# A change to a kernel

A Trainium2 kernel in raw Bass. Each change is traced through the code before it is run; then its result is given, and at the end why.

## The inputs

From the reference program:

~~~python
kernel_name = 'mk_adj_preln_d1_adj_r2_9495a3'
_drawn_inputs = setup_inputs
def setup_inputs(seed: int=0):
    np.random.seed(seed)
    _w = jnp.asarray
    def _rec_inputs():
        import jax
        import jax.numpy as jnp
        _gk = jax.random.key(seed)
        x = 7.22e-05 + 1 * jax.random.normal(jax.random.fold_in(_gk, 1), (8, 1024, 512), jnp.float32)
        _w = (1.0 + jnp.arange(1024, dtype=jnp.float32)) ** (-0.5)
        _w = _w / _w.mean()
        _pij = jnp.clip(0.00195312 * _w[:, None] * _w[None, :], 0.0, 1.0)
        _a = jax.random.uniform(jax.random.fold_in(_gk, 2), (8, 1024, 1024)) < _pij
        _a = jnp.logical_or(_a, jnp.eye(1024, dtype=bool))
        adj = _a.astype(jnp.int32)
        return (x, adj)
    x, adj = _rec_inputs()
    def _L0_gnn_setup():
        import jax, jax.numpy as jnp
        import numpy as np
        import math
        D_MODEL = 512
        N_HEADS = 16
        D_HEAD = D_MODEL // N_HEADS
        B, S = (4, 1024)
        key = jax.random.key(seed)
        ks = jax.random.split(key, 10)
        x = jax.random.normal(ks[0], (B, S, D_MODEL), dtype=jnp.float32)
        mask = jax.random.randint(ks[1], (B, S, S), 0, 2, dtype=jnp.int32)
        eye = jnp.eye(S, dtype=jnp.int32)[None]
        mask = jnp.maximum(mask, eye)
        std = 1.0 / math.sqrt(D_MODEL)
        Wq = jax.random.normal(ks[2], (D_MODEL, D_MODEL), dtype=jnp.float32) * std
        Wk = jax.random.normal(ks[3], (D_MODEL, D_MODEL), dtype=jnp.float32) * std
        Wv = jax.random.normal(ks[4], (D_MODEL, D_MODEL), dtype=jnp.float32) * std
        Wo = jax.random.normal(ks[5], (D_MODEL, D_MODEL), dtype=jnp.float32) * std
        bq = jnp.zeros((D_MODEL,), dtype=jnp.float32)
        bk = jnp.zeros((D_MODEL,), dtype=jnp.float32)
        bv = jnp.zeros((D_MODEL,), dtype=jnp.float32)
        bo = jnp.zeros((D_MODEL,), dtype=jnp.float32)
        return {'x': x, 'mask': mask, 'Wq': Wq, 'bq': bq, 'Wk': Wk, 'bk': bk, 'Wv': Wv, 'bv': bv, 'Wo': Wo, 'bo': bo}
    _L0_gnn_all = _L0_gnn_setup()
    _L0_gnn_in = {k: v for k, v in _L0_gnn_all.items() if k in ('Wq', 'bq', 'Wk', 'bk', 'Wv', 'bv', 'Wo', 'bo')}
    del _L0_gnn_all
    return {'x': x, 'adj': adj, 'L0_gnn_Wq': _L0_gnn_in['Wq'], 'L0_gnn_bq': _L0_gnn_in['bq'], 'L0_gnn_Wk': _L0_gnn_in['Wk'], 'L0_gnn_bk': _L0_gnn_in['bk'], 'L0_gnn_Wv': _L0_gnn_in['Wv'], 'L0_gnn_bv': _L0_gnn_in['bv'], 'L0_gnn_Wo': _L0_gnn_in['Wo'], 'L0_gnn_bo': _L0_gnn_in['bo']}
def setup_inputs(seed=0):
    import zlib
    import numpy as np
    out = dict(_drawn_inputs(seed))
    spreads = {'L0_gnn_bq': (0.0, 0.692),
     'L0_gnn_bk': (0.0, 0.8),
     'L0_gnn_bv': (0.0, 0.1),
     'L0_gnn_bo': (0.0, 0.1)}
    factors = {}
    for name, (base, spread) in spreads.items():
        noise = np.random.default_rng([zlib.crc32(name.encode()), seed]).standard_normal(out[name].shape)
        drawn = base * np.exp(spread * noise) if base else spread * noise
        out[name] = jnp.asarray(drawn.astype(out[name].dtype))
    for name, factor in factors.items():
        out[name] = (out[name] * factor).astype(out[name].dtype)
    return out
~~~

## The kernel

This version passes the check below. Parts that the changes do not touch are left out, as marked.

~~~python
import concourse.bass as bass
from concourse import mybir
from contextlib import ExitStack
B, S, D, H, P = 8, 1024, 512, 16, 128
DH = D // H
DC = D // P
QT = S // P
HG = P // DH
SCALE = float(DH) ** -0.5
EPS = 1e-5
MASKED = -1e30
F32 = mybir.dt.float32
# ... lines 13 to 16 left out
def general_attention(nc, flag, x, adj, Wq, bq, Wk, bk, Wv, bv, Wo, bo, ident, out, scratch):
    qT_s, kT_s, v_s, o_s = scratch
    ctx = ExitStack()
    with ctx:
        def sb(name, shape, dt=F32):
            return ctx.enter_context(nc.sbuf_tensor("g_" + name, shape, dt))
        def sem(name):
            return ctx.enter_context(nc.semaphore("g_" + name))
        w = [sb(n, [P, DC, D]) for n in ("wq", "wk", "wv", "wo")]
        bqk = [sb(n, [P, DC]) for n in ("bq", "bk")]
        bv_row, bo_row = sb("bv_row", [P, D]), sb("bo_row", [P, D])
        idt = sb("ident", [P, P])
# ... lines 29 to 37 left out
        bias = sb("bias", [P, QT, S])
# ... lines 39 to 48 left out
        ps = ctx.enter_context(nc.psum_tensor("g_ps", [P, 8, 512], F32))
# ... lines 50 to 57 left out
        gap = sb("gap", [P, 1])
# ... lines 59 to 70 left out
        x_t = x.rearrange("b (t p) d -> (b t) p d", p=P)
# ... lines 72 to 81 left out
        def _(sp):
# ... lines 83 to 117 left out
        def _(dve):
# ... lines 119 to 168 left out
        def _(act):
# ... lines 170 to 185 left out
        def _(pe):
# ... lines 187 to 229 left out
HALF = 512
UNITS = D // P
SWEEPS = S // HALF
PAIRS = HG // 2
TILES = SWEEPS * QT * PAIRS
SWEEP = QT * PAIRS
UP = 64.0
STACKED = 16 * 2 * P // DH
RING_KT = 4
# ... lines 239 to 244 left out
BIG = 1e30
PROJ = [("q", 0), ("q", 1), ("k", 0), ("k", 1), ("v", 0), ("v", 1)]
NORMS = ("n", 0)
PIECES = {"q": 12, "k": 12, "y": 12, "v": 48, "t": 4, "n": 16}
# ... lines 249 to 251 left out
SUMMED = {1: 0, 2: 2, 3: 4, 5: 6, 6: 8}
SUMS = 10
# ... lines 254 to 278 left out
]
STATS_AT = {(1, 15): 0, (1, 18): 1, (1, 21): 2, (1, 23): 3, (1, 26): 4, (1, 27): 5, (1, 28): 6, (1, 30): 7}
MEANS_AT, RSTD_AT, SHIFT_AT = (1, 31), (2, 1), (2, 5)
# ... lines 282 to 290 stand in the diff
    return {at: (*chunk, a, z) for at, a, z in zip(slots, cuts, cuts[1:]) if a < z}
def chunk_plan():
    plan = {}
    for b in range(B):
        for up in range(UNITS):
# ... lines 296 to 302 left out
PLAN = chunk_plan()
SEQUENCE = [c[:4] for at in sorted(PLAN) for c in PLAN[at] if c[5] == PIECES[c[2]]]
ENDS = {c[:4]: at for at in PLAN for c in PLAN[at] if c[5] == PIECES[c[2]]}
def after_products(lag):
    table = {}
    for c in SEQUENCE:
        if c[2:] in lag[c[1]]:
# ... lines 310 to 319 stand in the diff
    return count(kinds, PRO_CHUNKS) + sum(c[2] in kinds for c in SEQUENCE[:SEQUENCE.index(chunk)])
def two_before(chunk):
    i = SEQUENCE.index(chunk)
    return SEQUENCE[i - 2] if i >= 2 else None
def fast_attention(nc, x, adjT, Wq, bq, Wk, bk, Wv, bv, Wo, bo, ident, headones, out, parts, flag):
    ctx = ExitStack()
    with ctx:
        def sb(name, shape, dt=F32):
            return ctx.enter_context(nc.sbuf_tensor(name, shape, dt))
        def sem(name):
            return ctx.enter_context(nc.semaphore(name))
# ... lines 331 to 333 left out
        b_in = sb("b_in", [P, 3, DC])
        b_up = sb("b_up", [P, 3, DC])
        bo_row = sb("bo_row", [P, D])
        idt = sb("idt", [P, P])
        head1 = sb("head1", [P, HG], BF16)
# ... lines 339 to 341 left out
        gap = sb("gap", [P, 1])
# ... lines 343 to 351 left out
        part = {c: sb(f"{c}_part", [P, 2, S], F16) for c in "qk"}
        squares = sb("squares", [P, 2, S], BF16)
        norms = sb("norms", [P, 2 * QT * HG])
        stack = {c: sb(f"{c}_stack", [P, 2, HG, S], F16) for c in "qk"}
        v_sb = sb("v_sb", [P, 2, QT, P])
        ring = sb("ring", [P, RING_KT * PAIRS, 2 * HALF])
        acc = sb("acc", [P, 2, PAIRS, 2 * HALF])
        o_raw = sb("o_raw", [P, S])
# ... lines 360 to 379 stand in the diff
        stored = [sem(f"stored_{k}") for k in range(X_SLOTS)]
        x_t = x.rearrange("b (t p) d -> b t p d", p=P)
# ... lines 382 to 386 left out
        def slot_of(kt, pair):
            return kt % RING_KT * PAIRS + pair
# ... lines 389 to 395 stand in the diff
            return acc[:, t // 4, t // 2 % 2, t % 2 * D:(t % 2 + 1) * D]
        def unit_no(b, up):
            return b * UNITS + up
# ... lines 399 to 406 left out
        def _(sp):
            def load_x(b, t):
                sp.dma_start(x_in[:, t % X_SLOTS, :], x_rows[bass.ds((b + 1) * QT + (t - QT), 1)].rearrange("a p d -> p (a d)"))\
                    .then_inc(x_loaded[t % X_SLOTS], 16)
# ... lines 411 to 417 stand in the diff
                                     parts[kind][:, hl, :].rearrange("(h p) n -> p h n", h=HG)).then_inc(s["stack_loaded"], 16)
            def load_edges(g, i):
# ... lines 420 to 455 stand in the diff
                    for j in range(TILES):
                        G = U * TILES + j
                        for g, _, kind, t in [c for c in LOW_AT.get(G - 1, ()) if c[2] == "y"]:
# ... lines 459 to 461 left out
                        for c in [c for c in HIGH_AT.get(G - 1, ()) if c[2] in "qk"]:
                            if c[3] == 1:
                                sp.wait_ge(s["high_ready"], chunk_no(SPLIT, c) + 1)
                                store_part(c[2], 0)
                        for c in [c for c in LOW_AT.get(G - 1, ()) if c[2] in "qk"]:
                            if c[3] == 1:
                                sp.wait_ge(s["low_ready"], chunk_no(SPLIT, c) + 1)
# ... lines 469 to 472 left out
                        for g, _, kind, t in [c for c in LOW_AT.get(G - 3, ()) if c[2] == "y"]:
# ... lines 474 to 476 left out
                            elif not last:
                                load_x(g + 1, t + X_SLOTS - QT)
                        for g, u, kind, t in [c for c in LOW_AT.get(G - 3, ()) if c[2] in "qk"]:
# ... lines 480 to 486 stand in the diff
                        if last:
                            continue
                        if up == 1 and first and j < X_SLOTS:
# ... lines 490 to 494 left out
                        for c in [c for c in SEQUENCE if c[2] == "t" and ENDS[c] == G - 1]:
                            g, _, _, t = c
# ... lines 497 to 505 stand in the diff
                                    load_edges(b + 1, i + EDGE_SLOTS)
            graph(0, True, False)
# ... lines 508 to 510 left out
            for half in range(2):
                sp.wait_ge(s["den_done"], len(TERMS) * B * UNITS * SWEEPS)
                sp.dma_start(acc[:, half].rearrange("p a (c d) -> p (a c) d", d=D),
                             x_t[B - 1, QT // 2 * half:QT // 2 * (half + 1)].rearrange("t p d -> p t d")).then_inc(x_last_loaded[half], 16)
# ... lines 515 to 520 left out
        def _(pe):
            def bank_free(chunk):
                kind = chunk[2]
                if kind in SPLIT:
                    pe.wait_ge(s["low_ready"], chunk_no(SPLIT, chunk) + 1)
                elif kind == "v":
                    pe.wait_ge(s["v_ready"], chunk_no("v", chunk) + 1)
                elif kind == "y":
                    pe.wait_ge(s["y_ready"], chunk_no("y", chunk) + 1)
                else:
                    pe.wait_ge(s["norms_ready"], chunk_no("n", chunk) + 1)
            def chunk(b, up, kind, t, piece, to):
                U = unit_no(b, up)
                this = (b, up, kind, t)
                if piece == 0:
                    if kind == "q" and up == UNITS - 1:
                        pe.wait_ge(s["low_ready"], chunk_no(SPLIT, next(c for c in SEQUENCE if c[2] == "t" and c[0] == b and c[3] == t * QT // 2 + QT // 2 - 1)) + 1)
# ... lines 538 to 549 stand in the diff
            def products(kind, t, hg, piece, to, bank, tile):
                cols = slice(hg * P, (hg + 1) * P)
                for m in range(piece, to):
                    if kind == "t":
                        i = nc.tensor.transpose(bank[:, m * P:(m + 1) * P], tile[:, m * P:(m + 1) * P], idt[:])
                    elif kind in "qk":
                        k, c = divmod(m, DC)
                        w, h = ((w_hi, hT_hi), (w_hi, hT_lo), (w_lo, hT_hi))[k]
                        i = nc.tensor.matmul(bank, w[WQ if kind == "q" else WK][:, c, cols], h[:, c, t * HALF:(t + 1) * HALF],
                                             start=m == 0, stop=m == 3 * DC - 1)
                    elif kind == "v":
                        tt, km = divmod(m, 3 * DC)
                        k, c = divmod(km, DC)
                        w, h = ((w_hi, hT_hi), (w_lo, hT_hi), (w_hi, hT_lo))[k]
                        tok = slice((t * QT // 2 + tt) * P, (t * QT // 2 + tt + 1) * P)
                        i = nc.tensor.matmul(bank[:, tt * P:(tt + 1) * P], h[:, c, tok], w[WV][:, c, cols], start=km == 0, stop=km == 3 * DC - 1)
                    elif kind == "n":
                        jj, tt = divmod(m, QT)
                        i = nc.tensor.matmul(bank[:, m * HG:(m + 1) * HG], squares[:, jj, tt * P:(tt + 1) * P], head1[:], start=True, stop=True)
                    else:
                        k, c = divmod(m, DC)
                        w, o = ((w_hi, oT_hi), (w_lo, oT_hi), (w_hi, oT_lo))[k]
                        i = nc.tensor.matmul(bank, o[:, c, t * P:(t + 1) * P], w[WO][:, c, :], start=m == 0, stop=m == 3 * DC - 1)
                return i
            def scores(U, up, j):
# ... lines 575 to 582 stand in the diff
                    h = 2 * pair + hh
                    i = nc.tensor.matmul(ps_s(j)[:, hh, :], stack["k"][:, up % 2, h, kt * P:(kt + 1) * P],
                                         stack["q"][:, up % 2, h, half * HALF:(half + 1) * HALF], start=True, stop=True)
                i.then_inc(s["score_ready"], 1)
            def weighted(U, up, half, kt, very_first):
                V = U * SWEEPS + half
                if kt == 0:
                    if half == 0:
                        pe.wait_ge(s["v_ready"], 2 * (U + 1))
                    if not very_first:
                        pe.wait_ge(s["o_scaled"], V)
                pe.wait_ge(s["prob_ready"], V * SWEEP + PAIRS * (kt + 1))
# ... lines 595 to 614 left out
            def graph(b, first, last):
                for up in range(UNITS):
                    U = unit_no(b, up)
                    for j in range(TILES):
# ... lines 619 to 621 left out
                        elif not (last and up == UNITS - 1):
                            scores(U + 1, up + 1, 0)
                        if half == 0 and not (first and up == 0):
                            blocks(U - 1, up + 1, 1, r + SWEEP, False)
# ... lines 626 to 651 stand in the diff
            graph(B - 1, False, True)
            U = B * UNITS - 1
            for r in range(SWEEP, 2 * SWEEP):
                blocks(U, UNITS - 1, 1, r, False)
            pe.wait_ge(s["o_ready"], UNITS * B)
            for t in range(QT):
                products("y", t, 0, 0, PIECES["y"], ps[:, t, :], None).then_inc(s["chunk_ready"], 1)
        @block.scalar
        def _(act):
            def exp(U, j):
# ... lines 662 to 664 left out
                nc.scalar.activation(tile, tile, ACT.Exp, scale=SCALE / UP / UP).then_inc(s["prob_ready"], 1)
            def high(bank, kind, t, up, hg, stored_before, spare):
                half = slice(t * HALF, (t + 1) * HALF)
                if kind == "t":
                    nc.scalar.activation(hT_hi[:, :, t * P:(t + 1) * P], bank.rearrange("p (c n) -> p c n", n=P), ACT.Relu)\
# ... lines 670 to 676 stand in the diff
                    if spare is not None:
                        act.wait_ge(s["pv_done"], spare)
                    nc.scalar.activation(v_sb[:, (up + 1) % 2, t * QT // 2:(t + 1) * QT // 2, :], bank.rearrange("p (c n) -> p c n", n=P), ACT.Copy)\
                        .then_inc(s["v_ready"], 1)
            def square(ns, kind, t, normed):
                half = slice(t * HALF, (t + 1) * HALF)
                act.wait_ge(s["high_ready"], ns + 1)
                if normed is not None:
                    act.wait_ge(s["norms_ready"], normed)
                nc.scalar.activation(squares[:, "qk".index(kind), half], part[kind][:, 0, half], ACT.Square, scale=1 / UP).then_inc(s["squared"], 1)
            def reciprocal(V):
                act.wait_ge(s["den_done"], len(TERMS) * (V + 1))
                nc.scalar.activation(rden[:], ps[:, BANK_D, :], ACT.Ln).then_inc(s["ln_done"], 1)
# ... lines 690 to 696 left out
            def rstds(g):
                act.wait_ge(s["x_mean"], g + 1)
                nc.scalar.activation(rstd[:], mv[:, :, 1], ACT.Ln, bias=eps[:]).then_inc(s["ln_var"], 1)
                act.wait_ge(s["ln_var"], g + 1)
                nc.scalar.activation(rstd[:], rstd[:], ACT.Exp, scale=-0.5).then_inc(s["rstd_ready"], 1)
            def normalise(b, first, t):
# ... lines 703 to 706 left out
                nc.scalar.activation(tile, tile, ACT.Identity, bias=shift[:, t:t + 1], scale=rstd[:, t:t + 1]).then_inc(s["x_normed"], 1)
            def to_mask(g, i):
                half, kt = divmod(i, QT)
                act.wait_ge(edges_loaded[i % EDGE_SLOTS], 16 * (g * (2 * QT // EDGE_SLOTS) + i // EDGE_SLOTS + 1))
                nc.scalar.activation(mask[:, kt, half * HALF:(half + 1) * HALF], edges[:, i % EDGE_SLOTS, :].bitcast(U32), ACT.Relu,
                                     bias=big[:], scale=-BIG).then_inc(s["mask_ready"], 1)
            def graph(b, first, last):
                for up in range(UNITS):
# ... lines 715 to 720 stand in the diff
                            reciprocal(U * SWEEPS)
                        if j == O_HIGH_AT[up] and not (first and up == 0):
                            y_read = chunk_no(ALL, (b, 1, "y", QT - 1)) + 1 if up == 1 and not first else None
                            o_high(U - 1, (up - 1) % UNITS, y_read)
                        for c in HIGH_AT.get(U * TILES + j, ()):
# ... lines 726 to 737 stand in the diff
                            continue
                        if (up, j) == RSTD_AT:
                            rstds(b + 1)
                        if (up, j) in NORMALISE_AT:
                            normalise(b, first, NORMALISE_AT[up, j])
                        if up == UNITS - 1:
                            for i, m in enumerate(MASK_AT[UNITS - 1]):
                                if m == j:
# ... lines 746 to 765 stand in the diff
            graph(B - 1, False, True)
            U = B * UNITS - 1
            reciprocal(U * SWEEPS + 1)
            o_high(U, UNITS - 1, None)
        @block.vector
        def _(dve):
            def masked(U, j, very_first):
                half, r = divmod(j, SWEEP)
                kt, pair = divmod(r, PAIRS)
                V = U * SWEEPS + half
                before = (V - 1, kt + QT - RING_KT) if kt < RING_KT else (V, kt - RING_KT)
                if not (kt < RING_KT and very_first):
                    W, k = before
                    dve.wait_ge(s["pv_done"], QT * W + k + 1)
                    if k == QT - 1:
                        dve.wait_ge(s["den_done"], len(TERMS) * (W + 1))
                    else:
                        dve.wait_ge(s["sum_done"], SUMS * W + SUMMED[k if k in SUMMED else k + 1] + pair + 1)
# ... lines 784 to 787 left out
            def low(bank, ns, kind, t, hg, stored_before=None):
                half = slice(t * HALF, (t + 1) * HALF)
                dve.wait_ge(s["high_ready"], ns + 1)
                if kind == "t":
                    nc.vector.scalar_tensor_tensor(out=hT_lo[:, :, t * P:(t + 1) * P], in0=bank.rearrange("p (c n) -> p c n", n=P), scalar=0.0,
                                                   in1=hT_hi[:, :, t * P:(t + 1) * P], op0=ALU.max, op1=ALU.subtract).then_inc(s["low_ready"], 1)
# ... lines 794 to 800 stand in the diff
                dve.wait_ge(s["chunk_ready"], n + 1)
                nc.vector.tensor_tensor(norms[:], bank[:, 0:2 * QT * HG], norms[:], ALU.max).then_inc(s["norms_ready"], 1)
            def output(bank, n, g, t):
                dve.wait_ge(s["chunk_ready"], n + 1)
                dve.wait_ge(s["x_biased"], g * QT + t + 1)
                tile = x_in[:, t % X_SLOTS, :]
# ... lines 807 to 813 stand in the diff
                nc.vector.bn_stats(stats[:, t, :], tile).then_inc(s["x_stats"], 1)
            def means(g):
                dve.wait_ge(s["x_stats"], (g + 1) * QT)
# ... lines 817 to 824 left out
            def scale_o(U, half):
                V = U * SWEEPS + half
# ... lines 827 to 829 left out
                nc.vector.tensor_tensor(o_raw[:, half * HALF:(half + 1) * HALF], ps[:, BANK_O, :], rden[:], ALU.mult).then_inc(s["o_scaled"], 1)
# ... lines 831 to 834 left out
            def graph(b, first, last):
                for up in range(UNITS):
                    U = unit_no(b, up)
                    for j in range(TILES):
# ... lines 839 to 844 stand in the diff
                            scale_o(U, 0)
                        if j == O_LOW_AT[up] and not (first and up == 0):
                            o_low(U - 1, (up - 1) % UNITS)
# ... lines 848 to 861 left out
                        for c in LOW_AT.get(U * TILES + j, ()):
                            g, u, kind, t = c
                            if kind == "n":
                                largest_norms(chunk_bank(c), chunk_no(ALL, c))
# ... lines 866 to 872 stand in the diff
            nc.vector.memset(norms[:], 0.0).then_inc(s["const_ready"], 1)
            def weights_low(n):
                dve.wait_ge(s["w_hi_ready"], n + 1)
                nc.vector.scalar_tensor_tensor(out=w_lo[n][:], in0=staging(n), scalar=UP, in1=w_hi[n][:], op0=ALU.mult, op1=ALU.subtract)\
                    .then_inc(s["w_lo_ready"], 1)
            def normalise_first(t):
                if t == 0:
                    dve.wait_ge(s["rstd_ready"], 1)
                nc.vector.tensor_scalar(x_first(t), x_first(t), mv[:, t, 0:1], rstd[:, t:t + 1], ALU.subtract, ALU.mult).then_inc(s["x_normed"], 1)
# ... lines 882 to 908 stand in the diff
            graph(B - 1, False, True)
            U = B * UNITS - 1
# ... lines 911 to 913 left out
            for t in range(QT):
                dve.wait_ge(s["chunk_ready"], base + t + 1)
                dve.wait_ge(s["x_biased"], (B - 1) * QT + t + 1)
                nc.vector.scalar_tensor_tensor(out=x_last(t), in0=ps[:, t, :], scalar=1 / UP / UP, in1=x_last(t),
                                               op0=ALU.mult, op1=ALU.add).then_inc(s["y_ready"], 1)
# ... lines 919 to 921 left out
            nc.vector.scalar_tensor_tensor(out=limits[:, LIM_QK:LIMITS], in0=limits[:, LIM_N:LIM_N + HG], scalar=SCALE * SCALE,
                                           in1=limits[:, LIM_N + HG:LIM_QK], op0=ALU.mult, op1=ALU.mult).then_inc(s["verdict_step"], 1)
# ... lines 924 to 930 left out
        def _(pool):
            def sums(U, j, very_first):
                half, r = divmod(j, SWEEP)
                kt, pair = divmod(r, PAIRS)
                V = U * SWEEPS + half
                group, n = kt // 4, SUMS * V + SUMMED[kt] + pair
                pool.wait_ge(s["prob_ready"], U * TILES + j + 1)
# ... lines 938 to 943 stand in the diff
                nc.gpsimd.tensor_tensor(acc[:, group, pair, :], first_of, ring[:, slot_of(kt, pair), :], ALU.add).then_inc(s["sum_done"], 1)
            def bias_x(b, first, g, t):
                if b is None:
# ... lines 947 to 950 left out
                nc.gpsimd.tensor_tensor(tile, tile, bo_row[:], ALU.add).then_inc(s["x_biased"], 1)
            def graph(b, first, last):
                for up in range(UNITS):
                    U = unit_no(b, up)
                    for j in range(TILES):
                        if not first:
                            if (up, j) in BIAS_AT:
# ... lines 958 to 964 stand in the diff
            graph(B - 1, False, True)
            for t in range(QT):
# ... lines 967 to 969 left out
def program(nc, x, adj, adjT, Wq, bq, Wk, bk, Wv, bv, bv_cols, Wo, bo, ident, headones, out):
    scratch = [nc.dram_tensor(n, shape, F32, kind="Internal").ap()
               for n, shape in (("qT_s", [B, D, S]), ("kT_s", [B, D, S]), ("v_s", [B, S, D]), ("o_s", [B, S, D]))]
    parts = {c: nc.dram_tensor(c + "_parts", [P, 2, S], F16, kind="Internal").ap() for c in "qk"}
# ... lines 974 to 994 left out
~~~

## The check

Each version is built for the chip and then run in the instruction-level simulator with its race detector on. The run must end, and the outputs must be finite and agree with the reference within bounds. A version can fail by a data race, a semaphore race, a deadlock, NaN or inf, wrong values, a read of memory that it has not written, or a refusal by the build. The simulator fills memory that was never written with NaN and refuses most reads of bytes that still belong to an earlier tile.

## Change 1, to the kernel above

~~~diff
--- before.py
+++ after.py
@@ -282,9 +282,10 @@
 NORMALISE_AT = {(2, 5): 0, (2, 7): 1, (2, 9): 2, (2, 11): 3, (2, 19): 4, (2, 28): 5, (2, 30): 6, (3, 6): 7}
 BIAS_AT = {(0, 5): 0, (0, 7): 1, (0, 10): 2, (0, 11): 3, (0, 22): 4, (0, 26): 5, (0, 29): 6, (1, 0): 7}
 MASK_AT = {3: [17, 18, 20, 22, 23, 25, 27, 29], 0: [1, 4, 5, 7, 11, 12, 14, 15]}
+MASK_FIRST = [13, 15, 17, 19, 21, 23, 25, 27]
 RECIPROCAL_AT, SCALE_O_AT = 2, 5
 O_HIGH_AT, O_LOW_AT = [5, 15, 6, 5], [7, 19, 13, 7]
-EDGE_SLOTS = 2
+EDGE_SLOTS = 4
 def spread_out(chunk, slots):
     n = PIECES[chunk[2]]
     cuts = [n * i // len(slots) for i in range(len(slots) + 1)]
@@ -310,10 +311,13 @@
             table.setdefault(ENDS[c] + lag[c[1]][c[2:]], []).append(c)
     return table
 HIGH_AT, SQUARE_AT, LOW_AT = (after_products(lag) for lag in (HIGH_AFTER, SQUARE_AFTER, LOW_AFTER))
-PRO_CHUNKS = [("t", n) for n in range(QT)] + PROJ + [NORMS]
-WEIGHTS_AFTER = {("t", 3): 2, ("t", 7): 3}
+PRO_CHUNKS = [("t", n) for n in range(QT)] + [("q", 0), ("k", 0), ("q", 1), ("k", 1), ("v", 0), NORMS, ("v", 1)]
+EARLY_BANK_OF = [4, 5, 6, 7, 0, 1, 2, 3, 4, 5, 6, 7, 4, 6, 5]
+BANK_LEFT_BY = {("q", 0): ("t", 0), ("k", 0): ("t", 1), ("q", 1): ("t", 2), ("k", 1): ("t", 3), ("v", 0): ("q", 0), NORMS: ("q", 1), ("v", 1): ("k", 0)}
 ALL = "qkvtyn"
 SPLIT = "qkt"
+EARLY_LOWS = [("t", 0), ("t", 1), ("t", 2), ("t", 3), ("q", 0), ("k", 0), ("t", 4), ("t", 5), ("t", 6), ("t", 7), ("q", 1), ("k", 1)]
+LOWS_BEFORE = {c: n + 1 for n, c in enumerate(EARLY_LOWS)}
 def count(kinds, chunks):
     return sum(c[0] in kinds for c in chunks)
 def chunk_no(kinds, chunk):
@@ -360,20 +364,19 @@
         rden = sb("rden", [P, HALF])
         ps = ctx.enter_context(nc.psum_tensor("ps", [P, 8, HALF], F32))
         BANK_O, BANK_D, BANK_M = 4, 5, 6
-        EARLY_BANK, EARLY_BANKS = 4, 4
         def ps_s(j):
             return ps[:, 2 * (j % 2):2 * (j % 2) + 2, :]
         def chunk_bank(chunk):
             return ps[:, BANK_M + SEQUENCE.index(chunk) % 2, :]
         def early_bank(m):
-            return ps[:, EARLY_BANK + m % EARLY_BANKS, :]
-        names = ("w_loaded_0 w_loaded_1 x_first_0 x_first_1 x_last_0 x_last_1 q_high_stored k_high_stored q_low_stored k_low_stored w_hi_ready w_lo_ready const_ready const_loaded "
+            return ps[:, EARLY_BANK_OF[m], :]
+        names = ("w_loaded_0 w_loaded_1 w_loaded_2 w_loaded_3 x_first_0 x_first_1 x_first_2 x_first_3 x_last_0 x_last_1 q_high_stored k_high_stored q_low_stored k_low_stored w_hi_ready w_lo_ready const_ready ident_loaded biases_loaded const_loaded q_first_stored k_first_stored first_half_stacked second_half_stacked "
                  "stack_loaded chunk_ready high_ready low_ready v_ready norms_ready squared score_ready score_masked prob_ready "
                  "pv_done sum_done den_done ln_done rden_ready o_scaled o_hi_ready o_ready mask_ready x_stats x_mean ln_var rstd_ready shift_ready "
                  "x_normed x_biased y_ready limits_ready limits_everywhere verdict_step")
         s = {n: sem(n) for n in names.split()}
-        w_loaded = [s["w_loaded_0"], s["w_loaded_1"]]
-        x_first_loaded = [s["x_first_0"], s["x_first_1"]]
+        w_loaded = [s[f"w_loaded_{n}"] for n in range(4)]
+        x_first_loaded = [s[f"x_first_{n}"] for n in range(4)]
         x_last_loaded = [s["x_last_0"], s["x_last_1"]]
         x_loaded = [sem(f"x_loaded_{k}") for k in range(X_SLOTS)]
         edges_loaded = [sem(f"edges_loaded_{k}") for k in range(EDGE_SLOTS)]
@@ -389,7 +392,8 @@
         def head_of(tile, h):
             return tile[:, h % 2 * HALF:(h % 2 + 1) * HALF]
         def staging(n):
-            return ring[:, 4 * (n % 2):4 * (n % 2) + 2, :].rearrange("p a (c n) -> p (a c) n", n=D)
+            tile = ring[:, 4 * n:4 * n + 2, :] if n < 2 else acc[:, n - 2, :, :]
+            return tile.rearrange("p a (c n) -> p (a c) n", n=D)
         def x_first(t):
             return ring[:, (2, 3, 6, 7)[t // 2], t % 2 * D:(t % 2 + 1) * D]
         def x_last(t):
@@ -411,7 +415,7 @@
             def store_part(kind, hl):
                 sp.dma_start(parts[kind][:, hl, :], part[kind][:, hl, :]).then_inc(s[f"{kind}_{('high', 'low')[hl]}_stored"], 16)
             def load_stack(U, parity, kind, hl):
-                sp.wait_ge(s[f"{kind}_{('high', 'low')[hl]}_stored"], 16 * (U + 1))
+                sp.wait_ge(s[f"{kind}_{('high', 'low')[hl]}_stored"], 16 * U)
                 for quarter, which in enumerate({"q": (0, 1, 0, 1), "k": (0, 0, 1, 1)}[kind]):
                     if which == hl:
                         sp.dma_start(stack[kind][quarter * DH:(quarter + 1) * DH, parity, :, :],
@@ -420,36 +424,40 @@
                 half, kt = divmod(i, QT)
                 sp.dma_start(edges[:, i % EDGE_SLOTS, :], adj_t[at(g), kt, :, half * HALF:(half + 1) * HALF].rearrange("a p q -> p (a q)"))\
                     .then_inc(edges_loaded[i % EDGE_SLOTS], 16)
+            def store_first(kind, half):
+                tokens = slice(half * HALF, (half + 1) * HALF)
+                sp.dma_start(parts[kind][:, :, tokens], part[kind][:, :, tokens]).then_inc(s[kind + "_first_stored"], 16)
+            def load_first(kind, half):
+                tokens = slice(half * HALF, (half + 1) * HALF)
+                sp.wait_ge(s[kind + "_first_stored"], 16 * (half + 1))
+                for quarter, hl in enumerate({"q": (0, 1, 0, 1), "k": (0, 0, 1, 1)}[kind]):
+                    sp.dma_start(stack[kind][quarter * DH:(quarter + 1) * DH, 0, :, tokens],
+                                 parts[kind][:, hl, tokens].rearrange("(h p) n -> p h n", h=HG))\
+                        .then_inc(s[("first_half_stacked", "second_half_stacked")[half]], 16)
             def load_weights(n):
-                if n >= 2:
-                    sp.wait_ge(s["w_lo_ready"], n - 1)
-                sp.dma_start(staging(n), (Wq, Wk, Wv, Wo)[n].rearrange("(c p) n -> p c n", p=P)).then_inc(w_loaded[n % 2], 16)
-            for half in range(2):
-                sp.dma_start(ring[:, 2 + 4 * half:4 + 4 * half, :].rearrange("p a (c d) -> p (a c) d", d=D),
-                             x_t[0, QT // 2 * half:QT // 2 * (half + 1)].rearrange("t p d -> p t d")).then_inc(x_first_loaded[half], 16)
+                sp.dma_start(staging(n), (Wq, Wk, Wv, Wo)[n].rearrange("(c p) n -> p c n", p=P)).then_inc(w_loaded[n], 16)
+            for n in range(4):
+                sp.dma_start(ring[:, (2, 3, 6, 7)[n], :].rearrange("p (c d) -> p c d", d=D), x_t[0, 2 * n:2 * n + 2].rearrange("t p d -> p t d"))\
+                    .then_inc(x_first_loaded[n], 16)
             load_weights(0)
             load_weights(1)
-            for m, bias in enumerate((bq, bk, bv)):
-                sp.dma_start(b_in[:, m, :], bias).then_inc(s["const_loaded"], 16)
-            sp.dma_start(bo_row[:], bo.partition_broadcast(P)).then_inc(s["const_loaded"], 16)
-            sp.dma_start(idt[:], ident).then_inc(s["const_loaded"], 16)
-            sp.dma_start(head1[:], headones).then_inc(s["const_loaded"], 16)
             load_edges(0, 0)
-            load_edges(0, 1)
             load_weights(2)
+            for i in range(1, EDGE_SLOTS):
+                load_edges(0, i)
+            for n, (half, kind) in enumerate(((0, "q"), (0, "k"), (1, "q"), (1, "k"))):
+                sp.wait_ge(s["low_ready"], {0: QT // 2 + 1, 1: QT // 2 + 2, 2: QT + 3, 3: QT + 4}[n])
+                store_first(kind, half)
+                if n == 1:
+                    load_first("q", 0)
+                    load_first("k", 0)
+                if n == 3:
+                    load_first("q", 1)
+                if n >= 2:
+                    sp.wait_ge(s["mask_ready"], n - 1)
+                    load_edges(0, n - 2 + EDGE_SLOTS)
+            load_first("k", 1)
             load_weights(3)
-            for i in range(2, QT):
-                sp.wait_ge(s["mask_ready"], i - 1)
-                load_edges(0, i)
-            for n, kind in enumerate("qk"):
-                sp.wait_ge(s["low_ready"], QT + 2 * n + 2)
-                for hl in range(2):
-                    store_part(kind, hl)
-                for hl in range(2):
-                    load_stack(0, 0, kind, hl)
-            for i in range(QT, QT + 2):
-                sp.wait_ge(s["mask_ready"], i - 1)
-                load_edges(0, i)
             def graph(b, first, last):
                 for up in range(UNITS):
                     U = unit_no(b, up)
@@ -480,7 +488,11 @@
                             if t == 1:
                                 load_stack(unit_no(g, u) + 1, (u + 1) % 2, kind, 1)
                         if up == 0:
-                            for i, m in enumerate(MASK_AT[0]):
+                            kt = j // PAIRS + 1
+                            if first and j % PAIRS == 0 and 2 <= kt < QT:
+                                sp.wait_ge(s["mask_ready"], kt + 1)
+                                load_edges(0, kt + EDGE_SLOTS)
+                            for i, m in enumerate(MASK_FIRST if first else MASK_AT[0]):
                                 if m == j - 1 and QT + i + EDGE_SLOTS < 2 * QT:
                                     sp.wait_ge(s["mask_ready"], b * 2 * QT + QT + i + 1)
                                     load_edges(b, QT + i + EDGE_SLOTS)
@@ -497,9 +509,10 @@
                             sp.wait_ge(s["chunk_ready"], chunk_no(ALL, c) + 1)
                             load_x(*((g + 1, t + X_SLOTS) if t + X_SLOTS < QT else (g, t + X_SLOTS - QT)))
                         if up == UNITS - 1:
-                            if j in (6, 8):
-                                sp.wait_ge(s["mask_ready"], (b + 1) * 2 * QT - 2 + j // 8)
-                                load_edges(b + 1, j // 8)
+                            if j in (6, 8, 10, 12):
+                                i = j // 2 - 3
+                                sp.wait_ge(s["mask_ready"], (b + 1) * 2 * QT - EDGE_SLOTS + i + 1)
+                                load_edges(b + 1, i)
                             for i, m in enumerate(MASK_AT[UNITS - 1]):
                                 if m == j - 1:
                                     sp.wait_ge(s["mask_ready"], (b + 1) * 2 * QT + i + 1)
@@ -538,12 +551,17 @@
                     if kind == "t":
                         pe.wait_ge(s["x_normed"], (b + 1) * QT + t + 1)
                     if kind == "y":
+                        pe.wait_ge(s["w_lo_ready"], 4)
                         pe.wait_ge(s["o_ready"], UNITS * b)
                     if kind == "n":
                         pe.wait_ge(s["squared"], 4 * (U + 2))
                     before = two_before(this)
                     if before:
                         bank_free(before)
+                    elif SEQUENCE.index(this) == 0:
+                        pe.wait_ge(s["norms_ready"], 1)
+                    else:
+                        pe.wait_ge(s["low_ready"], QT + 4)
                 i = products(kind, t, (up + 1) % UNITS, piece, to, chunk_bank(this), x_in[:, t % X_SLOTS, :])
                 if to == PIECES[kind]:
                     i.then_inc(s["chunk_ready"], 1)
@@ -575,8 +593,13 @@
                 half, r = divmod(j, SWEEP)
                 kt, pair = divmod(r, PAIRS)
                 T = U * TILES + j
-                if j == 0:
-                    pe.wait_ge(s["stack_loaded"], STACKED * (U + 1))
+                if U == 0:
+                    if j == 0:
+                        pe.wait_ge(s["first_half_stacked"], 16 * 8)
+                    if j == QT:
+                        pe.wait_ge(s["second_half_stacked"], 16 * 8)
+                elif j == 0:
+                    pe.wait_ge(s["stack_loaded"], STACKED * U)
                 if not (isinstance(T, int) and T < 2):
                     pe.wait_ge(s["score_masked"], T - 1)
                 for hh in range(2):
@@ -626,26 +649,36 @@
                         if half == 1:
                             blocks(U, up, 0, r + SWEEP, first and up == 0)
                         blocks(U, up, half, r, first and up == 0 and half == 0)
+                        if first and up == 0 and j == 0:
+                            early("v", 1)
                         for run in PLAN.get(U * TILES + j, ()):
                             chunk(*run)
-            pe.wait_ge(s["const_loaded"], 16 * 6)
-            for m, (kind, t) in enumerate(PRO_CHUNKS):
-                if (kind, t) in PROJ[::2]:
-                    pe.wait_ge(s["w_lo_ready"], "qkv".index(kind) + 1)
+            def early(kind, t):
+                m = PRO_CHUNKS.index((kind, t))
+                bank = early_bank(m)
                 if kind == "t":
                     pe.wait_ge(s["x_normed"], t + 1)
-                if kind == "q" and t == 0:
-                    pe.wait_ge(s["low_ready"], QT)
+                else:
+                    pe.wait_ge(s["low_ready"], LOWS_BEFORE[BANK_LEFT_BY[kind, t]])
                 if kind == "n":
                     pe.wait_ge(s["squared"], 4)
-                if m >= EARLY_BANKS:
-                    pe.wait_ge(s["low_ready"], m - EARLY_BANKS + 1)
-                products(kind, t, 0, 0, PIECES[kind], early_bank(m), x_first(t)).then_inc(s["chunk_ready"], 1)
-            pe.wait_ge(s["w_lo_ready"], 4)
-            pe.wait_ge(s["low_ready"], QT + 4)
-            pe.wait_ge(s["v_ready"], 2)
-            pe.wait_ge(s["norms_ready"], 1)
+                if kind in "qk":
+                    pe.wait_ge(s["high_ready"], QT // 2 * (t + 1) + (2 if t else 0))
+                    products(kind, t, 0, 0, DC, bank, None)
+                    pe.wait_ge(s["low_ready"], LOWS_BEFORE["t", QT // 2 * (t + 1) - 1])
+                    products(kind, t, 0, DC, 2 * DC, bank, None)
+                    pe.wait_ge(s["w_lo_ready"], "qk".index(kind) + 1)
+                    products(kind, t, 0, 2 * DC, 3 * DC, bank, None).then_inc(s["chunk_ready"], 1)
+                else:
+                    if kind == "v":
+                        pe.wait_ge(s["w_lo_ready"], 3)
+                    products(kind, t, 0, 0, PIECES[kind], bank, x_first(t) if kind == "t" else None).then_inc(s["chunk_ready"], 1)
+            pe.wait_ge(s["ident_loaded"], 16)
+            for kind, t in PRO_CHUNKS[:QT + 5]:
+                early(kind, t)
             scores(0, 0, 0)
+            pe.wait_ge(s["const_loaded"], 16 * 2)
+            early("n", 0)
             graph(0, True, False)
             for b in range(1, B - 1):
                 graph(b, False, False)
@@ -670,7 +703,7 @@
                         .then_inc(s["high_ready"], 1)
                 elif kind in "qk":
                     if stored_before is not None:
-                        act.wait_ge(s[kind + "_high_stored"], stored_before)
+                        act.wait_ge(s[kind + ("_high_stored" if stored_before else "_first_stored")], stored_before or 2 * 16)
                     m = "qk".index(kind)
                     nc.scalar.activation(part[kind][:, 0, half], bank, ACT.Identity, bias=b_up[:, m, hg:hg + 1]).then_inc(s["high_ready"], 1)
                 else:
@@ -715,6 +748,10 @@
                     U = unit_no(b, up)
                     for j in range(TILES):
                         exp(U, j)
+                        if first and up == 0 and j == 0:
+                            early_high("v", 1)
+                        if first and up == 0 and j == 4:
+                            weights_high(3)
                         if j == RECIPROCAL_AT and not (first and up == 0):
                             reciprocal(U * SWEEPS - 1)
                         if j == SWEEP + RECIPROCAL_AT:
@@ -726,12 +763,12 @@
                             g, u, kind, t = c
                             W = unit_no(g, u)
                             act.wait_ge(s["chunk_ready"], chunk_no(ALL, c) + 1)
-                            high(chunk_bank(c), kind, t, u, (u + 1) % UNITS, 16 * (W + 1), 8 * SWEEPS * W if W else None)
+                            high(chunk_bank(c), kind, t, u, (u + 1) % UNITS, 16 * W, 8 * SWEEPS * W if W else None)
                         for c in SQUARE_AT.get(U * TILES + j, ()):
                             g, u, kind, t = c
                             square(chunk_no(SPLIT, c), kind, t, chunk_no("n", (g, u, *NORMS)))
                         if up == 0:
-                            for i, m in enumerate(MASK_AT[0]):
+                            for i, m in enumerate(MASK_FIRST if first else MASK_AT[0]):
                                 if m == j:
                                     to_mask(b, QT + i)
                         if last:
@@ -746,20 +783,36 @@
                                     to_mask(b + 1, i)
             nc.scalar.preload_act_table_set("natural_log_exp_and_others")
             def weights_high(n):
-                act.wait_ge(w_loaded[n % 2], 16 * (n // 2 + 1))
+                act.wait_ge(w_loaded[n], 16)
                 nc.scalar.activation(w_hi[n][:], staging(n), ACT.Copy, scale=UP).then_inc(s["w_hi_ready"], 1)
+            def early_high(kind, t):
+                m = PRO_CHUNKS.index((kind, t))
+                act.wait_ge(s["chunk_ready"], m + 1)
+                high(early_bank(m), kind, t, -1, 0, None, None)
+            act.dma_start(idt[:], ident).then_inc(s["ident_loaded"], 16)
+            for m, bias in enumerate((bq, bk, bv)):
+                act.dma_start(b_in[:, m, :], bias).then_inc(s["biases_loaded"], 16)
+            act.dma_start(head1[:], headones).then_inc(s["const_loaded"], 16)
+            act.dma_start(bo_row[:], bo.partition_broadcast(P)).then_inc(s["const_loaded"], 16)
+            act.wait_ge(s["const_ready"], 4)
+            rstds(0)
             weights_high(0)
+            for t in range(QT // 2):
+                early_high("t", t)
             weights_high(1)
-            act.wait_ge(s["const_ready"], 6)
-            rstds(0)
-            for m, (kind, t) in enumerate(PRO_CHUNKS):
-                if kind in "qkvt":
-                    act.wait_ge(s["chunk_ready"], m + 1)
-                    high(early_bank(m), kind, t, -1, 0, None, None)
-                if (kind, t) in WEIGHTS_AFTER:
-                    weights_high(WEIGHTS_AFTER[kind, t])
-                if kind in "qk":
-                    square(m, kind, t, None)
+            for t in range(QT // 2, QT):
+                early_high("t", t)
+            act.wait_ge(s["const_ready"], 5)
+            early_high("q", 0)
+            weights_high(2)
+            early_high("k", 0)
+            square(QT, "q", 0, None)
+            square(QT + 1, "k", 0, None)
+            early_high("q", 1)
+            square(QT + 2, "q", 1, None)
+            early_high("k", 1)
+            square(QT + 3, "k", 1, None)
+            early_high("v", 0)
             graph(0, True, False)
             for b in range(1, B - 1):
                 graph(b, False, False)
@@ -794,7 +847,7 @@
                 else:
                     m = "qk".index(kind)
                     if stored_before is not None:
-                        dve.wait_ge(s[kind + "_low_stored"], stored_before)
+                        dve.wait_ge(s[kind + ("_low_stored" if stored_before else "_first_stored")], stored_before or 2 * 16)
                     nc.vector.scalar_tensor_tensor(out=part[kind][:, 1, half], in0=bank, scalar=b_up[:, m, hg:hg + 1],
                                                    in1=part[kind][:, 0, half], op0=ALU.add, op1=ALU.subtract).then_inc(s["low_ready"], 1)
             def largest_norms(bank, n):
@@ -807,7 +860,7 @@
                 nc.vector.scalar_tensor_tensor(out=tile, in0=bank, scalar=1 / UP / UP, in1=tile, op0=ALU.mult, op1=ALU.add).then_inc(s["y_ready"], 1)
             def statistic(b, first, g, t):
                 if b is None:
-                    dve.wait_ge(x_first_loaded[t // (QT // 2)], 16)
+                    dve.wait_ge(x_first_loaded[t // 2], 16)
                 else:
                     x_landed(dve, b, first, "s", t)
                 tile = x_first(t) if b is None else x_in[:, t % X_SLOTS, :]
@@ -839,6 +892,12 @@
                         if up == 0 and j % PAIRS == 0:
                             dve.wait_ge(s["mask_ready"], b * 2 * QT + j // PAIRS + 1)
                         masked(U, j, first and up == 0 and j < SWEEP)
+                        if first and up == 0 and j == 0:
+                            largest_norms(early_bank(PRO_CHUNKS.index(NORMS)), PRO_CHUNKS.index(NORMS))
+                        if first and up == 0 and j == 6:
+                            weights_low(3)
+                        if first and up == 0 and j % PAIRS == 1 and 2 <= j // PAIRS + 2 < QT:
+                            to_mask_first(j // PAIRS + 2)
                         if j == SCALE_O_AT and not (first and up == 0):
                             scale_o(U - 1, 1)
                         if j == SWEEP + SCALE_O_AT:
@@ -866,7 +925,7 @@
                             elif kind == "y":
                                 output(chunk_bank(c), chunk_no(ALL, c), g - 1, t)
                             else:
-                                low(chunk_bank(c), chunk_no(SPLIT, c), kind, t, (u + 1) % UNITS, 16 * (unit_no(g, u) + 1))
+                                low(chunk_bank(c), chunk_no(SPLIT, c), kind, t, (u + 1) % UNITS, 16 * unit_no(g, u))
             nc.vector.memset(eps[:], EPS).then_inc(s["const_ready"], 1)
             nc.vector.memset(big[:], BIG).then_inc(s["const_ready"], 1)
             nc.vector.memset(ones[:], 1.0).then_inc(s["const_ready"], 1)
@@ -882,27 +941,30 @@
             def to_mask_first(kt):
                 dve.wait_ge(edges_loaded[kt % EDGE_SLOTS], 16 * (kt // EDGE_SLOTS + 1))
                 nc.vector.tensor_scalar(mask[:, kt, 0:HALF], edges[:, kt % EDGE_SLOTS, :], 0.0, BIG, ALU.is_equal, ALU.mult).then_inc(s["mask_ready"], 1)
+            def early_low(kind, t):
+                m = PRO_CHUNKS.index((kind, t))
+                low(early_bank(m), m, kind, t, 0)
             for t in range(QT):
                 statistic(None, True, 0, t)
-            dve.wait_ge(s["const_loaded"], 16 * 6)
-            nc.vector.tensor_scalar(b_up[:], b_in[:], UP, None, ALU.mult).then_inc(s["const_ready"], 1)
-            nc.vector.memset(gap[:], 0.0).then_inc(s["const_ready"], 1)
-            dve.wait_ge(s["const_ready"], 6)
             means(0)
-            weights_low(0)
             for t in range(QT):
                 normalise_first(t)
+            for t in range(QT // 2):
+                early_low("t", t)
+            weights_low(0)
+            dve.wait_ge(s["biases_loaded"], 16 * 3)
+            nc.vector.tensor_scalar(b_up[:], b_in[:], UP, None, ALU.mult).then_inc(s["const_ready"], 1)
             weights_low(1)
+            dve.wait_ge(s["const_ready"], 5)
+            early_low("q", 0)
+            early_low("k", 0)
+            for t in range(QT // 2, QT):
+                early_low("t", t)
+            weights_low(2)
+            early_low("q", 1)
             to_mask_first(0)
-            for m, (kind, t) in enumerate(PRO_CHUNKS):
-                if kind in SPLIT:
-                    low(early_bank(m), m, kind, t, 0)
-                if kind == "n":
-                    largest_norms(early_bank(m), m)
-                if (kind, t) in WEIGHTS_AFTER:
-                    weights_low(WEIGHTS_AFTER[kind, t])
-                if kind == "t" and t:
-                    to_mask_first(t)
+            to_mask_first(1)
+            early_low("k", 1)
             graph(0, True, False)
             for b in range(1, B - 1):
                 graph(b, False, False)
@@ -938,6 +1000,8 @@
                 begins = kt % 4 == 1
                 if begins and pair == 0 and not very_first:
                     pool.wait_ge(s["den_done"], len(TERMS) * (V - 1) + group + 1)
+                if begins and pair == 0 and very_first:
+                    pool.wait_ge(s["w_lo_ready"], 3 + group)
                 if not begins:
                     pool.wait_ge(s["sum_done"], n - 1)
                 first_of = ring[:, slot_of(kt - 1, pair), :] if begins else acc[:, group, pair, :]
@@ -958,7 +1022,7 @@
                                 bias_x(b, first, b - 1, BIAS_AT[up, j])
                         if j % SWEEP // PAIRS in SUMMED:
                             sums(U, j, first and up == 0 and j < SWEEP)
-            pool.wait_ge(s["const_loaded"], 16 * 6)
+            pool.wait_ge(s["const_loaded"], 16 * 2)
             graph(0, True, False)
             for b in range(1, B - 1):
                 graph(b, False, False)
~~~

### Trace

1. Hunks in order.
 - Constants: `MASK_FIRST`, `EDGE_SLOTS` 2 to 4 (two more 512-column `edges` slots).
 - Early tables: `PRO_CHUNKS` becomes t0..t7, q0, k0, q1, k1, v0, n, v1; `EARLY_BANK_OF`, `BANK_LEFT_BY`, `EARLY_LOWS`.
 - New semaphores; `w_loaded` and `x_first_loaded` get four each.
 - `staging(2)` and `staging(3)` move to `acc`.
 - SP: `load_stack` waits 16*U; `store_first`/`load_first`; reordered loads; edge reloads inside `graph`.
 - PE: first two `chunk` waits, U == 0 score waits, `early` in place of the prologue loop.
 - ACT: constant DMAs, explicit prologue, v1 and weight 3 moved into `graph`; `stored_before` lowered by one store.
 - DVE: explicit prologue, `gap` memset gone, norms, weight 3 and masks in `graph`.
 - Pool: `w_lo_ready` wait for `acc`, `const_loaded` 32.

2. Are numbers consistent between producers and chunk indices? PE emits t0..t7, q0, k0, q1, k1, v0, then n, then v1 at j=0: `chunk_ready` 1..15, matching the list. ACT's `high_ready` order is t0..t7 (1..8), q0 9, k0 10, q1 11, k1 12, equal to m+1 as `low` expects. DVE's `low_ready` order is t0..t3 (1..4), q0 5, k0 6, t4..t7 (7..10), q1 11, k1 12, exactly `EARLY_LOWS`. The squares use QT..QT+3 = 8..11, right for q0, k0, q1, k1.

3. Are banks free when reused? t0..t3 use 4..7 and t4..t7 use 0..3, all fresh. q0 in 4 waits low 1; k0 in 5 waits 2; q1 in 6 waits 3; k1 in 7 waits 4; v0 in 4 waits 5; n in 6 waits 11; v1 in 5 waits 6. Scores j=0,1 take banks 0..3, and q1 has already waited for low 10, so t4..t7 are read out. The first later chunk, bank 6, waits `norms_ready` 1; the second, bank 7, waits low 12. `weighted` waits `v_ready` 2 before bank 4. The bodies of `blocks` are left out, so the place of its first `weighted` relative to `early("v", 1)` is not visible.

4. What orders the weights before the early matmuls? The old loop waited `w_lo_ready` before the first q, k and v chunk, and `weights_low(n)` waits `w_hi_ready` n+1, so w_hi was covered too. The new q/k branch waits for `high_ready` and then runs `products(kind, t, 0, 0, DC, bank, None)`, which reads `w_hi[WQ]` or `w_hi[WK]` with no weight wait; `w_lo_ready` comes only before the third group.
 - q0: `high_ready` 4 is raised by ACT's t3. ACT runs `weights_high(0)` before t0, and the Trainium skill calls ScalarE's queue strict FIFO, so `w_hi[0]` is covered.
 - k0: `high_ready` again only 4*(0+1) = 4. ACT's order is `weights_high(0)`, t0..t3, then `weights_high(1)`, then t4..t7. The fourth increment therefore precedes `weights_high(1)`, which itself waits `w_loaded[1]`.

5. Could an earlier wait on PE close k0? Its history before that matmul: `ident_loaded`, `x_normed` 1..8 (DVE's `normalise_first`), then in q0 low 1, high 4, low 4, `w_lo_ready` 1, then in k0 low 2 and high 4. Low 4 is DVE's t3, which waits high 4. `w_lo_ready` 1 is `weights_low(0)`, which waits `w_hi_ready` 1, that is `weights_high(0)`. None follows `weights_high(1)`. k0's own `w_lo_ready` 2 would, but it stands after the first eight matmuls, `w_hi`·`hT_hi` and `w_hi`·`hT_lo`. The ACT write of `w_hi[1]` and the PE read of it are unordered.

6. How likely is the bad order in time? After t3, ACT needs one 2048-element pass for `w_hi[1]`; DVE needs low t3 plus a similar pass for `w_lo[0]`, and then PE finishes q0. In usual timing the write may end first if Wk has landed. Nothing enforces it: a late Wk lets k0 read unwritten memory. Other chunks: q1 and k1 wait high 10, after `weights_high(1)`; v0 waits `w_lo_ready` 3. Only k0 is exposed.

7. Does the prologue deadlock? DVE's lows t0..t3 need ACT t0..t3; `weights_low(1)` needs `weights_high(1)`, which ACT runs without waiting on `const_ready` 5; then b_up gives 5 and q0's high can run. q1 needs high 10 and low 10, both before any q1 result. SP's mask 1 and 2 come from DVE after low q1, before low k1. No cycle.

8. Do the stack counts fit? Each half gets four q and four k quarters' worth of DMAs: two kinds times four quarters = 8, so 128 is right. j=8 is kt=4, the first use of k's second half. Later units: 16*U shifts by the one store now counted on `*_first_stored`, and STACKED*U by unit 0's stack loads, now counted on `first_half_stacked` and `second_half_stacked`; W=0 waits 32 on `*_first_stored`. Consistent.

9. Masks and edges: SP loads edges 0..3, then 4 after mask 1, 5 after mask 2, kt+4 for kt=2..7 after mask kt+1, then 12..15 after masks 9..12. DVE makes mask 2 at j=1 and mask 7 at j=11; ACT's mask 8 follows exp(13), behind masked(13) on DVE if exp waits for the mask (those lines are left out), so increments stay ordered. Mask 15 at j=27 precedes masked j=30. For the next graph, slot i waits (b+1)*16-4+i+1, the count of edge 12+i.

10. Moved memory: `acc[:, 0]` is staging 2 and Pool's group 0 waits `w_lo_ready` 3; group 1 waits 4. `weights_low(3)` at j=6 needs ACT j=4, both before Pool's kt=5. `const_ready` is 4 memsets plus b_up = 5. The remaining uses of `gap` are left out. Edge slots add 4 KiB; the SBUF total cannot be formed here.

11. The forecast rests on `early("k", 0)`: a PE read of `w_hi[1]` that no wait orders after ACT's `weights_high(1)`. The missing order holds in every schedule, although favourable timing could still give right values. A race report should come first; uninitialised data or NaN would be the secondary symptom.

Verdict before the run: it fails with a data race (chance of passing: 22 in 100).

### Result

The version failed with a data race.

~~~text
RaceCondition: Single-core race (core 0)
READ(wk_hi) without proper synchronization with prior op WRITE(wk_hi) which is Activation instruction #14, but this READ is only synchronized with Activation instructions through #13.
Prior Instruction I-14895 : ACT Activation wait:S[w_loaded_1]>=16 out=[dt.float16@wk_hi_set:[[2048, 128], [1, 2048]]] in=[dt.float32@ring_set+4096:[[8192, 128], [1, 2048]], 0, 64, 0] func=ActivationFunctionType.Copy  update:S[w_hi_ready]++1
Current Instruction I-1493 :  PE Matmult wait:S[high_ready]>=4 out=[dt.float32@ps_set+2560:[[4096, 128], [1, 512]]] in=[dt.float16@hT_hi_set:[[4096, 128], [1, 512]], dt.float16@wk_hi_set:[[2048, 128], [1, 128]]] start_tensor_calc=True stop_tensor_calc=False tile_size=(128, 128) tile_position=(0, 0) 
~~~

## Trying a fix

Steps 4 and 5 found this fault. The PE read, waiting `high_ready` >= 4, is `early("k", 0)`'s first matmul, writing bank 5; Activation instruction #14, waiting `w_loaded_1` >= 16, is `weights_high(1)`. Repair needs the second `w_hi_ready` increment before that matmul.

~~~diff
--- before.py
+++ after.py
@@ -665,4 +665,5 @@
                 if kind in "qk":
                     pe.wait_ge(s["high_ready"], QT // 2 * (t + 1) + (2 if t else 0))
+                    pe.wait_ge(s["w_hi_ready"], "qk".index(kind) + 1)
                     products(kind, t, 0, 0, DC, bank, None)
                     pe.wait_ge(s["low_ready"], LOWS_BEFORE["t", QT // 2 * (t + 1) - 1])
~~~

For `k`, `w_hi_ready` reaches 2 only when `weights_high(1)` completes; for `q`, 1 suffices. ACT raises these in order and reaches weight 1 without any projection result, so the wait adds neither a cycle nor a semaphore race. `v` is covered by `w_lo_ready` 3. The remaining risk is a later fault hidden by this early stop, such as a left-out use of `gap` or reuse of `parts`. Chance of passing: 77 in 100.

The patched version passed the check.

The pass confirms that the one added wait is enough: k0's first matmul now follows `weights_high(1)`. The patched version was not run on a chip. This is a cure. It gives up only k0's start ahead of that write; k0's first eight matmuls can still run before `w_lo_ready` 2. For q0, q1 and k1 the wait repeats order already present, and no other printed place needs it.

## Why change 1 failed

A semaphore count raised by a compute instruction covers the compute that its producer had issued up to that increment and what the producer had waited for by then, and nothing that it issues later; ACT's issue order decides this case. In the passing kernel `pe.wait_ge(s["w_lo_ready"], "qkv".index(kind) + 1)` stood before each kind's first matmul and, through `weights_low(n)`, covered `w_hi` too.

The Trainium skill's architecture page says engines synchronize only through semaphores, so a chip is exposed as well: a late Wk load lets k0 read memory that does not yet hold the weights (not run).

The trace in hindsight. The forecast was right. Steps 4 and 5 decided it. Step 7 has one order wrong: DVE issues the `b_up` scaling, which raises `const_ready` to 5, before `weights_low(1)`, not after it; its finding of no cycle stands. Recounted: `chunk_ready` 1 to 15, low counts 4, 6, 10 and 12, 128 = 16 × 8 for each stacked half, masks 2 to 7 at j = 1 to 11, and five `const_ready` increments. The patched version adds only the `w_hi_ready` wait in the q/k branch (1 for q0 and q1, 2 for k0 and k1) and passes; for steps 7 to 10 that shows no failure in the simulator and proves no hunk by itself. Steps 3, 9 and 10 left `blocks`, `exp`, the uses of `gap` and the SBUF total open, on left-out lines. The NaN named as secondary in step 11 was not seen.

To carry over. When a matmul group is split so that its first pieces start before an old combined wait, list every operand which that wait covered, and check for each piece and each index that a wait before it, new or earlier, is on a count that follows the last write of each operand: raised by that write itself, by a later compute instruction of the engine whose compute made the write, on or behind a later explicit drain of that engine, or behind a wait for it that the producer made.
